# Raw-Bass GNN layer for 3125 nodes and 53125 sorted edges: windowed scatter by one-hot matmul, pipelined gathers and a general fallback path

A Trainium2 kernel in raw Bass, reviewed for correctness before it was run.

## The reference

~~~python
import numpy as np
import jax
import jax.numpy as jnp
def _softmax(x, axis=-1):
    return jax.nn.softmax(x, axis=axis)
def _gelu(x):
    return jax.nn.gelu(x, approximate=True)
def _silu(x):
    return jax.nn.silu(x)
def _sigmoid(x):
    return jax.nn.sigmoid(x)
def _layernorm(x, axis=-1, eps=1e-05):
    m = jnp.mean(x, axis=axis, keepdims=True)
    v = jnp.var(x, axis=axis, keepdims=True)
    return (x - m) / jnp.sqrt(v + eps)
def _scatter_add(tgt, idx, src, axis=0):
    return tgt.at[idx].add(src)
def _segment_sum(src, seg, n):
    return jax.ops.segment_sum(src, seg, n)
kernel_name = 'mk_gnn_preln_d1_gnn_r32_5732be'
def setup_inputs(seed: int=0):
    np.random.seed(seed)
    _w = jnp.asarray
    def _rec_inputs():
        import jax
        import jax.numpy as jnp
        _gk = jax.random.key(seed)
        x = -8.776e-05 + 1 * jax.random.normal(jax.random.fold_in(_gk, 1), (3125, 256), jnp.float32)
        _s = jax.random.randint(jax.random.fold_in(_gk, 2), (25000,), 0, 3125, jnp.int32)
        _d = jax.random.randint(jax.random.fold_in(_gk, 3), (25000,), 0, 3125, jnp.int32)
        _loop = jnp.arange(3125, dtype=jnp.int32)
        src = jnp.concatenate([_s, _d, _loop])
        dst = jnp.concatenate([_d, _s, _loop])
        _o = jnp.argsort(dst, stable=True)
        src = src[_o]
        dst = dst[_o]
        edge_attr_10 = jax.random.uniform(jax.random.fold_in(_gk, 13), (53125, 10), jnp.float32, 0.0, 1)
        edge_attr_4 = 0.000924777 + 0.999162 * jax.random.normal(jax.random.fold_in(_gk, 14), (53125, 4), jnp.float32)
        node_vec1 = jax.random.uniform(jax.random.fold_in(_gk, 15), (3125, 1), jnp.float32, 0.0, 1)
        return (x, src, dst, edge_attr_10, edge_attr_4, node_vec1)
    x, src, dst, edge_attr_10, edge_attr_4, node_vec1 = _rec_inputs()
    def _L0_gnn_setup():
        import jax, jax.numpy as jnp
        import numpy as np
        import math
        N_NODES = 625
        N_EDGES = 10000
        MUL = 64
        N_BASIS = 10
        N_HID = 100
        W_NUMEL = 4 * MUL
        def _split(x):
            s = x[..., :MUL]
            v = x[..., MUL:].reshape(x.shape[:-1] + (MUL, 3))
            return (s, v)
        def _fctp(s, v, W0, W1, attr, fan_in):
            inv = 1.0 / math.sqrt(fan_in)
            o0 = jnp.einsum('nu,uk->nk', s, W0) * attr * inv
            o1 = jnp.einsum('num,uk->nkm', v, W1) * attr[..., None] * inv
            return (o0, o1)
        key = jax.random.key(seed)
        ks = jax.random.split(key, 16)
        node_input = jax.random.normal(ks[0], (N_NODES, 4 * MUL), dtype=jnp.float32)
        node_attr = jnp.ones((N_NODES, 1), dtype=jnp.float32)
        node_deg = jax.random.randint(ks[1], (N_NODES, 1), 1, 33).astype(jnp.float32)
        edge_src = jax.random.randint(ks[2], (N_EDGES,), 0, N_NODES)
        edge_dst = jax.random.randint(ks[3], (N_EDGES,), 0, N_NODES)
        edge_attr = jax.random.normal(ks[4], (N_EDGES, 4), dtype=jnp.float32)
        edge_length_embedded = jax.random.uniform(ks[5], (N_EDGES, N_BASIS), dtype=jnp.float32)
        W_li0 = jax.random.normal(ks[6], (MUL, MUL), dtype=jnp.float32)
        W_li1 = jax.random.normal(ks[7], (MUL, MUL), dtype=jnp.float32)
        W_lm0 = jax.random.normal(ks[8], (MUL, MUL), dtype=jnp.float32)
        W_lm1 = jax.random.normal(ks[9], (MUL, MUL), dtype=jnp.float32)
        W_mlp1 = jax.random.normal(ks[10], (N_BASIS, N_HID), dtype=jnp.float32)
        W_mlp2 = jax.random.normal(ks[11], (N_HID, W_NUMEL), dtype=jnp.float32)
        W_lo0 = jax.random.normal(ks[12], (2 * MUL, MUL), dtype=jnp.float32)
        W_lo1 = jax.random.normal(ks[13], (2 * MUL, MUL), dtype=jnp.float32)
        return dict(node_input=node_input, node_attr=node_attr, node_deg=node_deg, edge_attr=edge_attr, edge_length_embedded=edge_length_embedded, W_li0=W_li0, W_li1=W_li1, W_lm0=W_lm0, W_lm1=W_lm1, W_mlp1=W_mlp1, W_mlp2=W_mlp2, W_lo0=W_lo0, W_lo1=W_lo1, edge_src=edge_src, edge_dst=edge_dst)
    _L0_gnn_all = _L0_gnn_setup()
    _L0_gnn_in = {k: v for k, v in _L0_gnn_all.items() if k in ('W_li0', 'W_li1', 'W_lm0', 'W_lm1', 'W_mlp1', 'W_mlp2', 'W_lo0', 'W_lo1')}
    del _L0_gnn_all
    return {'x': x, 'src': src, 'dst': dst, 'edge_attr_10': edge_attr_10, 'edge_attr_4': edge_attr_4, 'node_vec1': node_vec1, 'L0_gnn_W_li0': _L0_gnn_in['W_li0'], 'L0_gnn_W_li1': _L0_gnn_in['W_li1'], 'L0_gnn_W_lm0': _L0_gnn_in['W_lm0'], 'L0_gnn_W_lm1': _L0_gnn_in['W_lm1'], 'L0_gnn_W_mlp1': _L0_gnn_in['W_mlp1'], 'L0_gnn_W_mlp2': _L0_gnn_in['W_mlp2'], 'L0_gnn_W_lo0': _L0_gnn_in['W_lo0'], 'L0_gnn_W_lo1': _L0_gnn_in['W_lo1']}
def reference(x, src, dst, edge_attr_10, edge_attr_4, node_vec1, L0_gnn_W_li0, L0_gnn_W_li1, L0_gnn_W_lm0, L0_gnn_W_lm1, L0_gnn_W_mlp1, L0_gnn_W_mlp2, L0_gnn_W_lo0, L0_gnn_W_lo1):
    import jax
    import jax.numpy as jnp
    def _L0_gnn_ref(node_input, node_attr, node_deg, edge_attr, edge_length_embedded, W_li0, W_li1, W_lm0, W_lm1, W_mlp1, W_mlp2, W_lo0, W_lo1, edge_src, edge_dst):
        import jax, jax.numpy as jnp
        import numpy as np
        import math
        N_NODES = 625
        N_EDGES = 10000
        MUL = 64
        N_BASIS = 10
        N_HID = 100
        W_NUMEL = 4 * MUL
        def _split(x):
            s = x[..., :MUL]
            v = x[..., MUL:].reshape(x.shape[:-1] + (MUL, 3))
            return (s, v)
        def _fctp(s, v, W0, W1, attr, fan_in):
            inv = 1.0 / math.sqrt(fan_in)
            o0 = jnp.einsum('nu,uk->nk', s, W0) * attr * inv
            o1 = jnp.einsum('num,uk->nkm', v, W1) * attr[..., None] * inv
            return (o0, o1)
        N = node_input.shape[0]
        x0, x1 = _split(node_input)
        f0, f1 = _fctp(x0, x1, W_li0, W_li1, node_attr, MUL)
        deg_isqrt = 1.0 / jnp.sqrt(node_deg)
        f0 = f0 * deg_isqrt
        f1 = f1 * deg_isqrt[..., None]
        m0, m1 = _fctp(x0, x1, W_lm0, W_lm1, node_attr, MUL)
        h = jax.nn.silu(edge_length_embedded @ W_mlp1 / math.sqrt(N_BASIS))
        ew = h @ W_mlp2 / math.sqrt(N_HID)
        wa, wb, wc, wd = (ew[:, :MUL], ew[:, MUL:2 * MUL], ew[:, 2 * MUL:3 * MUL], ew[:, 3 * MUL:])
        g0 = f0[edge_src]
        g1 = f1[edge_src]
        y0 = edge_attr[:, 0]
        y1 = edge_attr[:, 1:4]
        m0a = wa * g0 * y0[:, None]
        m0b = wb * jnp.einsum('eum,em->eu', g1, y1) / math.sqrt(3.0)
        m1a = wc[:, :, None] * g0[:, :, None] * y1[:, None, :]
        m1b = wd[:, :, None] * g1 * y0[:, None, None]
        s_mid = jax.ops.segment_sum(jnp.concatenate([m0a, m0b], axis=1), edge_dst, num_segments=N)
        v_mid = jax.ops.segment_sum(jnp.concatenate([m1a, m1b], axis=1), edge_dst, num_segments=N)
        s_mid = s_mid * deg_isqrt
        v_mid = v_mid * deg_isqrt[..., None]
        o0, o1 = _fctp(s_mid, v_mid, W_lo0, W_lo1, node_attr, 2 * MUL)
        c_s, c_x = (math.sin(math.pi / 8), math.cos(math.pi / 8))
        out0 = c_s * m0 + c_x * o0
        out1 = c_s * m1 + c_x * o1
        return jnp.concatenate([out0, out1.reshape(N, 3 * MUL)], axis=1)
    deg = jnp.maximum(jax.ops.segment_sum(jnp.ones(dst.shape, jnp.float32), dst, num_segments=3125), 1.0)
    h = jnp.maximum(_layernorm(x, axis=-1), 0.0)
    x = x + _L0_gnn_ref(h, node_vec1, deg[:, None], edge_attr_4, edge_attr_10, L0_gnn_W_li0, L0_gnn_W_li1, L0_gnn_W_lm0, L0_gnn_W_lm1, L0_gnn_W_mlp1, L0_gnn_W_mlp2, L0_gnn_W_lo0, L0_gnn_W_lo1, src, dst)
    return x
_drawn_inputs = setup_inputs
def setup_inputs(seed=0):
    import zlib
    import numpy as np
    out = dict(_drawn_inputs(seed))
    spreads = {}
    factors = {'edge_attr_10': 6.221,
     'edge_attr_4': 2.882,
     'L0_gnn_W_li0': 3.881,
     'L0_gnn_W_li1': 4.391,
     'L0_gnn_W_mlp1': 2.767,
     'L0_gnn_W_mlp2': 2.934,
     'L0_gnn_W_lo0': 5.569,
     'L0_gnn_W_lo1': 3.324,
     'L0_gnn_W_lm0': 43.349,
     'L0_gnn_W_lm1': 24.156}
    for name, (base, spread) in spreads.items():
        noise = np.random.default_rng([zlib.crc32(name.encode()), seed]).standard_normal(out[name].shape)
        drawn = base * np.exp(spread * noise) if base else spread * noise
        out[name] = jnp.asarray(drawn.astype(out[name].dtype))
    for name, factor in factors.items():
        out[name] = (out[name] * factor).astype(out[name].dtype)
    return out
~~~

## The kernel

A first version; none has passed the check yet.

The kernel runs the whole layer in one launch: layernorm and ReLU, the input projections, a per-edge MLP, messages, a segment sum over sorted destinations, and the output projection with its residual. Because the destinations are sorted, each 128-edge tile is expected to fall in a 16-node window, so messages are reduced by one-hot matmuls and added into an SBUF accumulator at a base held in a register. A flag computed on the device picks a slower general path if any tile leaves its window. All engines are ordered by hand with counted semaphores, and one arena is shared by the degree one-hots, the accumulator, the projected rows, the gathered rows and the products.

~~~python
import math
from contextlib import ExitStack
import concourse.bass as bass
from concourse import mybir
NODES, EDGES, MUL, BASIS, HID = 3125, 53125, 64, 10, 100
P = 128
WIDTH = 4 * MUL
NT = -(-NODES // P)
NODES_PAD = NT * P
BODY = 16
ET = -(-EDGES // (P * BODY)) * BODY
EDGES_PAD = ET * P
ET_FULL = EDGES // P
LAST_EDGES = EDGES - ET_FULL * P
ITERS = ET // BODY
HALF = BODY // 2
WIN = 16
LO = 64
HI = 50
GROUPS = 5
BLOCKS = 9
SLOTS = HALF
EPS = 1e-5
C_S, C_X = math.sin(math.pi / 8), math.cos(math.pi / 8)
def gnn_layer(nc, x_nodes, src_t, dst_t, el_t, edge_y, attr_t, w_li0, w_li1, w_lm0, w_lm1, w_mlp1, w_mlp2,
              w_lo0, w_lo1, out):
    f32, bf16, i32 = mybir.dt.float32, mybir.dt.bfloat16, mybir.dt.int32
    ALU, ACT, AX = mybir.AluOpType, mybir.ActivationFunctionType, mybir.AxisListType
    ctx = ExitStack()
    with ctx:
        def sb(name, shape, dt=f32):
            return ctx.enter_context(nc.sbuf_tensor(name, shape, dt))
        def sem(name):
            return ctx.enter_context(nc.semaphore(name))
        table = nc.dram_tensor("table", (NODES_PAD, WIDTH), f32, kind="Internal").ap()
        ACC = GROUPS * NODES_PAD
        arena = sb("arena", [P, (LO + HI) * ET // 2])
        onehot = arena[:, 0:(LO + HI) * ET // 2].bitcast(bf16).rearrange("p (j t) -> p j t", t=ET)
        acc = arena[:, 0:ACC].rearrange("p (g n) -> p g n", g=GROUPS)
        f_rows = arena[:, ACC:ACC + NT * WIDTH].rearrange("p (t f) -> p t f", t=NT)
        g_rows = arena[:, ACC:ACC + SLOTS * WIDTH].rearrange("p (s f) -> p s f", s=SLOTS)
        at = ACC + SLOTS * WIDTH
        XB = 2
        prods = arena[:, at:at + XB * 2 * BLOCKS * MUL].rearrange("p (s t b u) -> p s t b u", s=XB, t=2, b=BLOCKS)
        x_sb = sb("x_sb", [P, NT, WIDTH])
        hT = sb("hT", [P, NT, WIDTH])
        stats = sb("stats", [P, NT, 6])
        mean_var = sb("mean_var", [P, NT, 2])
        std = sb("std", [P, NT])
        rstd = sb("rstd", [P, NT])
        shift = sb("shift", [P, NT])
        normed = sb("normed", [P, 4, WIDTH])
        ident = sb("ident", [P, P])
        ones = sb("ones", [P, P])
        iota = sb("iota", [P, P])
        attr = sb("attr", [P, NT])
        deg = sb("deg", [P, NT])
        sdeg = sb("sdeg", [P, NT])
        isq = sb("isq", [P, NT])
        c_f = sb("c_f", [P, NT])
        c_m = sb("c_m", [P, NT])
        c_o = sb("c_o", [P, NT])
        a8 = sb("a8", [P, NT])
        src_i = sb("src_i", [P, ET], i32)
        dst_i = sb("dst_i", [P, ET], i32)
        hi_i = sb("hi_i", [P, ET], i32)
        lo_i = sb("lo_i", [P, ET], i32)
        hi_b = sb("hi_b", [P, ET], bf16)
        lo_b = sb("lo_b", [P, ET], bf16)
        dst_f = sb("dst_f", [P, ET])
        rel = sb("rel", [P, ET])
        below = sb("below", [P, ET])
        outside = sb("outside", [P, ET])
        any_out = sb("any_out", [P, 1])
        flag = sb("flag", [1, 1], i32)
        bases = sb("bases", [1, ET + 2 + BODY], i32)
        y_sb = sb("y_sb", [P, ET, 4])
        li_a = sb("li_a", [P, P])
        li_b = sb("li_b", [P, P])
        lm_a = sb("lm_a", [P, P])
        lm_b = sb("lm_b", [P, P])
        lo_w = sb("lo_w", [P, 4, P])
        twice = sb("twice", [LO, 2 * LO])
        hist = sb("hist", [LO, HI])
        w1 = sb("w1", [BASIS, HID])
        w2_raw = sb("w2_raw", [HID, WIDTH])
        w2 = sb("w2", [HID, WIDTH])
        idx = sb("idx", [P, 2, HALF], i32)
        el = sb("el", [BASIS, 2, HALF * P])
        hid = sb("hid", [HID, 2, 4 * P])
        oh = sb("oh", [P, 2, HALF, WIN])
        sel = sb("sel", [P, 2, HALF, 4, WIN])
        o_sb = sb("o_sb", [P, 4, WIDTH])
        slow_sel = sb("slow_sel", [P, 4, P])
        slow_dst = sb("slow_dst", [P, 1])
        bank = [ctx.enter_context(nc.psum_tensor(f"bank{i}", [P, 512], f32)) for i in range(8)]
        hist_ps = bank[0][0:LO, 0:HI]
        deg_ps = bank[0][:, 128:128 + HI]
        out_ps = bank[0][0:1, 64:65]
        base_ps = bank[1][:, 0:ET]
        hid_ps = bank[0:2]
        ew_ps = [b[:, :].rearrange("p (t f) -> p t f", t=2) for b in bank[2:6]]
        msg_ps = [b[:, 0:2 * GROUPS * WIN].rearrange("p (t g j) -> p t g j", t=2, g=GROUPS) for b in bank[6:8]]
        zeroed = sem("zeroed")
        consts = sem("consts")
        dst_in, src_in, y_in, attr_in, w_in = (sem(n) for n in ("dst_in", "src_in", "y_in", "attr_in", "w_in"))
        x_in = [sem(f"x_in{c}") for c in range(5)]
        v_step = sem("v_step")
        base_mm, hist_mm, out_mm = sem("base_mm"), sem("hist_mm"), sem("out_mm")
        hist_ready, deg_mm = sem("hist_ready"), sem("deg_mm")
        dstf_ready, onehots_ready, anyout_ready = sem("dstf_ready"), sem("onehots_ready"), sem("anyout_ready")
        stats_ready, std_ready, normed_ready = sem("stats_ready"), sem("std_ready"), sem("normed_ready")
        trans_done, hT_ready, f_done, f_scaled = sem("trans_done"), sem("hT_ready"), sem("f_done"), sem("f_scaled")
        m_done, res_done = sem("m_done"), sem("res_done")
        deg_ready, sdeg_ready, cf_ready = sem("deg_ready"), sem("sdeg_ready"), sem("cf_ready")
        flag_ready, w2_ready, acc_zeroed, bases_ready = (sem(n) for n in ("flag_ready", "w2_ready", "acc_zeroed", "bases_ready"))
        table_out = sem("table_out")
        acc_ready = sem("acc_ready")
        fin_mm, fin_done = sem("fin_mm"), sem("fin_done")
        o_out = [sem(f"o_out{i}") for i in range(4)]
        el_ready = [sem(f"el_ready{b}") for b in range(2)]
        gathered = [sem(f"gathered{s}") for s in range(SLOTS)]
        idx_ready, hid_mm, silu_done, ew_mm = sem("idx_ready"), sem("hid_mm"), sem("silu_done"), sem("ew_mm")
        prod_done, msg_mm, add_done, oh_done, sel_ready = (sem(n) for n in ("prod_done", "msg_mm", "add_done", "oh_done", "sel_ready"))
        g_el, g_idx, g_row, g_hid, g_silu, g_ew, g_prod, g_sel, g_msg, g_add, g_chain = (
            sem("g_" + n) for n in ("el", "idx", "row", "hid", "silu", "ew", "prod", "sel", "msg", "add", "chain"))
        block = ctx.enter_context(nc.Block())
        NW = 18
        def flagged(eng):
            eng.wait_ge(flag_ready, 1)
            return eng.value_load(flag[0:1, 0:1], min_val=0, max_val=1)
        @block.sync
        def _(sp):
            sp.dma_start(dst_i[:, :], dst_t).then_inc(dst_in, 16)
            x_v = x_nodes.rearrange("(t p) f -> p t f", p=P)
            for c in range(5):
                sp.dma_start(x_sb[:, 5 * c:5 * c + 5, :], x_v[:, 5 * c:5 * c + 5, :]).then_inc(x_in[c], 16)
            sp.dma_start(src_i[:, :], src_t).then_inc(src_in, 16)
            sp.dma_start(y_sb[:, :, :], edge_y.rearrange("p (t k) -> p t k", k=4)).then_inc(y_in, 16)
            t_v = table.rearrange("(t p) f -> p t f", p=P)
            for c in range(5):
                sp.wait_ge(f_scaled, 5 * c + 5)
                sp.dma_start(t_v[:, 5 * c:5 * c + 5, :], f_rows[:, 5 * c:5 * c + 5, :]).then_inc(table_out, 16)
            def load_el(i, b):
                sp.dma_start(el[:, b, :], el_t[:, bass.ds((i * 2 + b) * HALF * P, HALF * P)]).then_inc(el_ready[b], 16)
            fl = flagged(sp)
            with sp.If(fl == 0):
                load_el(0, 0)
                load_el(0, 1)
                with sp.Fori(1, ITERS) as i:
                    for b in range(2):
                        sp.wait_ge(hid_mm, i * 4 + (2 * b - 2))
                        load_el(i, b)
            with sp.Else():
                with sp.Fori(0, ET) as t:
                    sp.wait_ge(g_hid, t)
                    sp.dma_start(el[:, 0, 0:P], el_t[:, bass.ds(t * P, P)]).then_inc(g_el, 16)
            o_v = out.rearrange("(t p) f -> t p f", p=P)
            for t in range(NT):
                sp.wait_ge(fin_done, t + 1)
                sp.dma_start(o_v[t, :, :], o_sb[:, t % 4, :]).then_inc(o_out[t % 4], 16)
            for s in range(4):
                sp.wait_ge(o_out[s], 16 * len(range(s, NT, 4)))
        @block.gpsimd
        def _(pool):
            for w in (li_a, li_b, lm_a, lm_b):
                nc.gpsimd.memset(w[:, :], 0.0).then_inc(zeroed, 1)
            nc.gpsimd.memset(lo_w[:, :, :], 0.0).then_inc(zeroed, 1)
            nc.gpsimd.memset(ones[:, :], 1.0).then_inc(consts, 1)
            nc.gpsimd.iota(iota[:, :], pattern=[[1, P]], base=0, channel_multiplier=0,
                           allow_small_or_imprecise_dtypes=True).then_inc(consts, 1)
            nc.gpsimd.memset(ident[:, :], 0.0).then_inc(consts, 1)
            pool.wait_ge(consts, 3)
            nc.gpsimd.affine_select(out=ident[:, :], in_=ident[:, :], compare_op=ALU.not_equal, fill=1.0, base=0,
                                    pattern=[[-1, P]], channel_multiplier=1).then_inc(consts, 1)
            pool.wait_ge(consts, 4)
            for h in range(2):
                nc.gpsimd.tensor_copy(twice[:, h * LO:h * LO + LO], ident[0:LO, 0:LO]).then_inc(consts, 1)
            pool.wait_ge(hist_mm, 1)
            nc.gpsimd.memset(acc, 0.0).then_inc(acc_zeroed, 1)
            pool.wait_ge(src_in, 16)
            fl = flagged(pool)
            def copy_idx(i, b):
                nc.gpsimd.tensor_copy(idx[:, b, :], src_i[:, bass.ds((i * 2 + b) * HALF, HALF)]).then_inc(idx_ready, 1)
            def body(i, first):
                for k in range(BODY):
                    b = k // HALF
                    if k % HALF == 0:
                        copy_idx(i, b)
                    pool.wait_ge(table_out, 5 * 16)
                    if k % HALF == 0:
                        pool.wait_ge(idx_ready, i * 2 + (b + 1))
                    if not (first and k < SLOTS):
                        pool.wait_ge(prod_done, i * (BODY // 2) + ((k - SLOTS) // 2 + 1))
                    nc.gpsimd.indirect_dma_start(
                        g_rows[:, k % SLOTS, :], None, table[:, :],
                        bass.IndirectOffsetOnAxis(idx[:, b, k % HALF:k % HALF + 1], 0)).then_inc(gathered[k % SLOTS], 16)
            with pool.If(fl == 0):
                body(0, True)
                with pool.Fori(1, ITERS) as i:
                    body(i, False)
            with pool.Else():
                with pool.Fori(0, ET) as t:
                    pool.wait_ge(g_prod, t)
                    nc.gpsimd.tensor_copy(idx[:, 0, 0:1], src_i[:, bass.ds(t, 1)]).then_inc(g_idx, 1)
                    pool.wait_ge(table_out, 5 * 16)
                    pool.wait_ge(g_idx, t + 1)
                    nc.gpsimd.indirect_dma_start(g_rows[:, 0, :], None, table[:, :],
                                                 bass.IndirectOffsetOnAxis(idx[:, 0, 0:1], 0)).then_inc(g_row, 16)
        @block.tensor
        def _(pe):
            pe.wait_ge(consts, 6)
            pe.wait_ge(dstf_ready, 1)
            nc.tensor.matmul(base_ps, ones[0:1, :], dst_f[0:1, :], start=True, stop=True).then_inc(base_mm, 1)
            pe.wait_ge(onehots_ready, 1)
            for t in range(ET_FULL + 1):
                n = P if t < ET_FULL else LAST_EDGES
                last = nc.tensor.matmul(hist_ps, onehot[0:n, 0:LO, t], onehot[0:n, LO:LO + HI, t],
                                        start=(t == 0), stop=(t == ET_FULL))
            last.then_inc(hist_mm, 1)
            pe.wait_ge(hist_ready, 1)
            nc.tensor.matmul(deg_ps, twice[:, :], hist[:, :], start=True, stop=True).then_inc(deg_mm, 1)
            pe.wait_ge(w_in, NW * 16)
            def transposes(t):
                pe.wait_ge(normed_ready, t + 1)
                if t >= 2:
                    pe.wait_ge(hT_ready, t - 1)
                for h in range(2):
                    last = nc.tensor.transpose(bank[6 + t % 2][:, h * P:h * P + P],
                                               normed[:, t % 4, h * P:h * P + P], ident[:, :])
                last.then_inc(trans_done, 1)
            def project(t, banks, wa, wb, freed, done):
                if t >= 2:
                    pe.wait_ge(freed, t - 1)
                for h, w in enumerate((wa, wb)):
                    last = nc.tensor.matmul(banks[t % 2][:, h * P:h * P + P], hT[:, t, h * P:h * P + P], w[:, :],
                                            start=True, stop=True)
                last.then_inc(done, 1)
            for t in range(NT + 2):
                if t < NT:
                    transposes(t)
                if t >= 2:
                    pe.wait_ge(hT_ready, t - 1)
                    project(t - 2, bank[2:4], li_a, li_b, f_scaled, f_done)
            pe.wait_ge(anyout_ready, 1)
            nc.tensor.matmul(out_ps, any_out[:, :], ones[:, 0:1], start=True, stop=True).then_inc(out_mm, 1)
            for t in range(NT):
                project(t, bank[4:6], lm_a, lm_b, res_done, m_done)
            fl = flagged(pe)
            pe.wait_ge(w2_ready, 1)
            def hidden(i, c):
                b = c // 2
                if c % 2 == 0:
                    pe.wait_ge(el_ready[b], i * 16 + 16)
                if not (isinstance(i, int) and 4 * i + c < 2):
                    pe.wait_ge(silu_done, i * 4 + (c - 1))
                nc.tensor.matmul(hid_ps[c % 2][0:HID, :], w1[:, :], el[:, b, (c % 2) * 512:(c % 2) * 512 + 512],
                                 start=True, stop=True).then_inc(hid_mm, 1)
            def edge_weights(i, q):
                g = q // 2
                if q % 2 == 0:
                    pe.wait_ge(silu_done, i * 4 + (g + 1))
                if not (isinstance(i, int) and 8 * i + q < 4):
                    pe.wait_ge(prod_done, i * 8 + (q - 3))
                for tt in range(2):
                    e0 = (q % 2) * 2 * P + tt * P
                    last = nc.tensor.matmul(ew_ps[q % 4][:, tt, :], hid[:, g % 2, e0:e0 + P], w2[:, :],
                                            start=True, stop=True)
                last.then_inc(ew_mm, 1)
            def messages(i, q):
                pe.wait_ge(prod_done, i * 8 + (q + 1))
                if q % 4 == 0:
                    pe.wait_ge(sel_ready, i * 2 + (q // 4 + 1))
                if not (isinstance(i, int) and 8 * i + q < 2):
                    pe.wait_ge(add_done, i * 16 + 2 * (q - 1))
                for tt in range(2):
                    T = 2 * q + tt
                    pr = prods[:, q % 2, tt, :, :].rearrange("p b u -> p (b u)")
                    s = sel[:, (T // HALF) % 2, T % HALF, :, :]
                    for n, (block, m, k, g) in enumerate(MESSAGES):
                        last = nc.tensor.matmul(msg_ps[q % 2][0:m, tt, g, :], pr[:, block * MUL:block * MUL + m], s[:, k, :],
                                                start=True, stop=True)
                last.then_inc(msg_mm, 1)
            def body(i):
                for c in range(4):
                    hidden(i, c)
                    for q in (2 * c - 2, 2 * c - 1):
                        if not (isinstance(i, int) and q < 0):
                            edge_weights(*at_pair(i, q))
                        if not (isinstance(i, int) and q < 1):
                            messages(*at_pair(i, q - 1))
            with pe.If(fl == 0):
                body(0)
                with pe.Fori(1, ITERS) as i:
                    body(i)
                edge_weights(ITERS - 1, 6)
                messages(ITERS - 1, 5)
                edge_weights(ITERS - 1, 7)
                messages(ITERS - 1, 6)
                messages(ITERS - 1, 7)
            with pe.Else():
                with pe.Fori(0, ET) as t:
                    pe.wait_ge(g_el, t * 16 + 16)
                    nc.tensor.matmul(hid_ps[0][0:HID, 0:P], w1[:, :], el[:, 0, 0:P],
                                     start=True, stop=True).then_inc(g_hid, 1)
                    pe.wait_ge(g_silu, t + 1)
                    nc.tensor.matmul(ew_ps[0][:, 0, :], hid[:, 0, 0:P], w2[:, :], start=True, stop=True).then_inc(g_ew, 1)
                    pe.wait_ge(acc_zeroed, 1)
                    pe.wait_ge(g_prod, t + 1)
                    with pe.Fori(0, NT) as w:
                        pe.wait_ge(g_sel, t * NT + w + 1)
                        pr = prods[:, 0, 0, :, :].rearrange("p b u -> p (b u)")
                        for block, m, k, g in GENERAL:
                            into = bank[6][0:m, g * P:g * P + P] if g < 4 else bank[7][0:m, 0:P]
                            last = nc.tensor.matmul(into, pr[:, block * MUL:block * MUL + m], slow_sel[:, k, :],
                                                    start=True, stop=True)
                        last.then_inc(g_msg, 1)
            pe.wait_ge(acc_ready, 1)
            for t in range(NT):
                o_ps = bank[t % 4]
                if t >= 4:
                    pe.wait_ge(fin_done, t - 3)
                cols = o_ps[:, 0:WIDTH].rearrange("p (j u) -> p j u", j=4)
                for n, (g, w, j) in enumerate(((0, 0, slice(0, 2)), (3, 1, slice(2, 4)), (1, 2, slice(0, 2)),
                                               (2, 3, slice(0, 3, 2)), (4, 2, slice(0, 4, 3)))):
                    last = nc.tensor.matmul(cols[:, j, :], acc[:, g, t * P:t * P + P],
                                            lo_w[:, w, :].rearrange("p (j u) -> p j u", j=2),
                                            start=(n == 0), stop=(n == GROUPS - 1))
                last.then_inc(fin_mm, 1)
        @block.scalar
        def _(act):
            act.dma_start(attr[:, :], attr_t).then_inc(attr_in, 16)
            act.dma_start(w1[:, :], w_mlp1).then_inc(w_in, 16)
            act.dma_start(w2_raw[:, :], w_mlp2).then_inc(w_in, 16)
            act.wait_ge(zeroed, 5)
            A, B = slice(0, MUL), slice(MUL, P)
            act.dma_start(li_a[A, A], w_li0).then_inc(w_in, 16)
            act.dma_start(li_a[B, B], w_li1).then_inc(w_in, 16)
            act.dma_start(li_b[A, A], w_li1).then_inc(w_in, 16)
            act.dma_start(li_b[B, B], w_li1).then_inc(w_in, 16)
            act.dma_start(lm_a[A, A], w_lm0).then_inc(w_in, 16)
            act.dma_start(lm_a[B, B], w_lm1).then_inc(w_in, 16)
            act.dma_start(lm_b[A, A], w_lm1).then_inc(w_in, 16)
            act.dma_start(lm_b[B, B], w_lm1).then_inc(w_in, 16)
            act.dma_start(lo_w[A, 0, A], w_lo0[0:MUL, :]).then_inc(w_in, 16)
            act.dma_start(lo_w[B, 0, B], w_lo1[MUL:P, :]).then_inc(w_in, 16)
            act.dma_start(lo_w[A, 1, A], w_lo1[MUL:P, :]).then_inc(w_in, 16)
            act.dma_start(lo_w[B, 1, B], w_lo1[MUL:P, :]).then_inc(w_in, 16)
            act.dma_start(lo_w[A, 2, A], w_lo0[MUL:P, :]).then_inc(w_in, 16)
            act.dma_start(lo_w[B, 2, B], w_lo1[0:MUL, :]).then_inc(w_in, 16)
            act.dma_start(lo_w[A, 3, B], w_lo1[0:MUL, :]).then_inc(w_in, 16)
            act.dma_start(lo_w[B, 3, A], w_lo0[MUL:P, :]).then_inc(w_in, 16)
            act.wait_ge(stats_ready, 1)
            nc.scalar.activation(std[:, :], mean_var[:, :, 1], ACT.Sqrt).then_inc(std_ready, 1)
            act.wait_ge(deg_ready, 1)
            nc.scalar.activation(sdeg[:, :], deg[:, :], ACT.Sqrt).then_inc(sdeg_ready, 1)
            for t in range(NT + 2):
                if t < NT:
                    act.wait_ge(trans_done, t + 1)
                    nc.scalar.activation(hT[:, t, :], bank[6 + t % 2][:, 0:WIDTH], ACT.Relu).then_inc(hT_ready, 1)
                if t == 1:
                    act.wait_ge(cf_ready, 1)
                if t >= 2:
                    act.wait_ge(f_done, t - 1)
                    nc.scalar.activation(f_rows[:, t - 2, :], bank[2 + t % 2][:, 0:WIDTH], ACT.Copy,
                                         scale=c_f[:, t - 2:t - 1]).then_inc(f_scaled, 1)
            fl = flagged(act)
            def silu(i, c):
                act.wait_ge(hid_mm, i * 4 + (c + 1))
                if not (isinstance(i, int) and 4 * i + c < 2):
                    act.wait_ge(ew_mm, i * 8 + (2 * c - 2))
                nc.scalar.activation(hid[:, c % 2, :], hid_ps[c % 2][0:HID, :], ACT.Silu,
                                     scale=1.0 / math.sqrt(BASIS)).then_inc(silu_done, 1)
            with act.If(fl == 0):
                for c in range(4):
                    silu(0, c)
                with act.Fori(1, ITERS) as i:
                    for c in range(4):
                        silu(i, c)
            with act.Else():
                with act.Fori(0, ET) as t:
                    act.wait_ge(g_hid, t + 1)
                    act.wait_ge(g_ew, t)
                    nc.scalar.activation(hid[:, 0, 0:P], hid_ps[0][0:HID, 0:P], ACT.Silu,
                                         scale=1.0 / math.sqrt(BASIS)).then_inc(g_silu, 1)
        @block.vector
        def _(dve):
            chain = [0]
            def link(ins):
                chain[0] += 1
                ins.then_inc(v_step, 1)
                dve.wait_ge(v_step, chain[0])
            dve.wait_ge(dst_in, 16)
            nc.vector.tensor_copy(dst_f[:, :], dst_i[:, :]).then_inc(dstf_ready, 1)
            nc.vector.tensor_scalar(hi_i[:, :], dst_i[:, :], 6, None, ALU.arith_shift_right)
            link(nc.vector.tensor_scalar(lo_i[:, :], dst_i[:, :], LO - 1, None, ALU.bitwise_and))
            nc.vector.tensor_copy(lo_b[:, :], lo_i[:, :])
            link(nc.vector.tensor_copy(hi_b[:, :], hi_i[:, :]))
            for j in range(LO):
                nc.vector.tensor_scalar(onehot[:, j, :], lo_b[:, :], float(j), None, ALU.is_equal)
            for j in range(HI):
                last = nc.vector.tensor_scalar(onehot[:, LO + j, :], hi_b[:, :], float(j), None, ALU.is_equal)
            last.then_inc(onehots_ready, 1)
            for t in range(NT):
                if t % 5 == 0:
                    dve.wait_ge(x_in[t // 5], 16)
                last = nc.vector.bn_stats(stats[:, t, :], x_sb[:, t, :])
            link(last)
            for t in range(NT):
                last = nc.vector.bn_aggr(mean_var[:, t, :], stats[:, t, :])
            link(last)
            nc.vector.tensor_scalar(mean_var[:, :, 1], mean_var[:, :, 1], EPS, None, ALU.add).then_inc(stats_ready, 1)
            dve.wait_ge(std_ready, 1)
            link(nc.vector.reciprocal(rstd[:, :], std[:, :]))
            link(nc.vector.scalar_tensor_tensor(shift[:, :], mean_var[:, :, 0], -1.0, rstd[:, :], ALU.mult, ALU.mult))
            def normalise(t):
                if t >= 4:
                    dve.wait_ge(trans_done, t - 3)
                nc.vector.tensor_scalar(normed[:, t % 4, :], x_sb[:, t, :], rstd[:, t:t + 1], shift[:, t:t + 1],
                                        ALU.mult, ALU.add).then_inc(normed_ready, 1)
            for t in range(4):
                normalise(t)
            link(nc.vector.memset(deg[:, :], 1.0))
            dve.wait_ge(hist_mm, 1)
            nc.vector.tensor_copy(hist[:, :], hist_ps).then_inc(hist_ready, 1)
            dve.wait_ge(deg_mm, 1)
            pairs = deg_ps.rearrange("p (t r) -> p t r", r=2)
            nc.vector.tensor_scalar(deg[0:MUL, 0:NT], pairs[0:MUL, 0:NT, 0], 1.0, None, ALU.max)
            nc.vector.tensor_scalar(deg[MUL:P, 0:NT], pairs[MUL:P, 0:NT, 1], 1.0, None, ALU.max).then_inc(deg_ready, 1)
            dve.wait_ge(attr_in, 16)
            dve.wait_ge(sdeg_ready, 1)
            nc.vector.tensor_scalar(a8[:, :], attr[:, :], 1.0 / math.sqrt(MUL), None, ALU.mult)
            link(nc.vector.reciprocal(isq[:, :], sdeg[:, :]))
            nc.vector.tensor_tensor(c_f[:, :], a8[:, :], isq[:, :], ALU.mult).then_inc(cf_ready, 1)
            nc.vector.tensor_scalar(c_m[:, :], a8[:, :], C_S, None, ALU.mult)
            dve.wait_ge(cf_ready, 1)
            link(nc.vector.tensor_scalar(c_o[:, :], c_f[:, :], C_X * math.sqrt(MUL) / math.sqrt(2 * MUL), None, ALU.mult))
            for t in range(4, 12):
                normalise(t)
            dve.wait_ge(base_mm, 1)
            link(nc.vector.tensor_tensor(rel[:, :], dst_f[:, :], base_ps, ALU.subtract))
            nc.vector.memset(outside[:, :], 0.0)
            link(nc.vector.tensor_scalar(below[:, :], rel[:, :], 0.0, None, ALU.is_lt))
            for n, cols in ((P, slice(0, ET_FULL)), (LAST_EDGES, slice(ET_FULL, ET_FULL + 1))):
                last = nc.vector.scalar_tensor_tensor(outside[0:n, cols], rel[0:n, cols], WIN - 0.5, below[0:n, cols],
                                                      ALU.is_gt, ALU.add)
            link(last)
            nc.vector.reduce_max(any_out[:, :], outside[:, :], AX.X).then_inc(anyout_ready, 1)
            nc.vector.memset(bases[:, :], 0)
            dve.wait_ge(v_step, chain[0])
            link(nc.vector.memset(bases[:, 0:1], 0))
            nc.vector.tensor_copy(bases[0:1, 2:2 + ET], dst_i[0:1, :]).then_inc(bases_ready, 1)
            dve.wait_ge(w_in, NW * 16)
            k = 1.0 / math.sqrt(HID)
            for n, (o, s) in enumerate(((0, k), (2, k), (3, k), (1, k / math.sqrt(3.0)))):
                last = nc.vector.tensor_scalar(w2[:, n * MUL:(n + 1) * MUL], w2_raw[:, o * MUL:(o + 1) * MUL], s, None, ALU.mult)
            last.then_inc(w2_ready, 1)
            for t in range(12, NT):
                normalise(t)
            dve.wait_ge(out_mm, 1)
            nc.vector.tensor_scalar(flag[:, :], out_ps, 1.0, None, ALU.min).then_inc(flag_ready, 1)
            for t in range(NT):
                dve.wait_ge(m_done, t + 1)
                nc.vector.scalar_tensor_tensor(x_sb[:, t, :], bank[4 + t % 2][:, 0:WIDTH], c_m[:, t:t + 1], x_sb[:, t, :],
                                               ALU.mult, ALU.add).then_inc(res_done, 1)
            fl = flagged(dve)
            dve.wait_ge(y_in, 16)
            dve.wait_ge(consts, 4)
            dve.wait_ge(acc_zeroed, 1)
            dve.wait_ge(bases_ready, 1)
            def select(i, b):
                T0 = (i * 2 + b) * HALF
                n = [P, HALF, WIN]
                nc.vector.tensor_tensor(oh[:, b, :, :], iota[:, 0:WIN].unsqueeze(1).broadcast_to(n),
                                        rel[:, bass.ds(T0, HALF)].unsqueeze(2).broadcast_to(n),
                                        ALU.is_equal).then_inc(oh_done, 1)
                if not (isinstance(i, int) and i == 0):
                    dve.wait_ge(msg_mm, i * 8 + 4 * (b - 1))
                dve.wait_ge(oh_done, i * 2 + (b + 1))
                n = [P, HALF, 4, WIN]
                nc.vector.tensor_tensor(sel[:, b, :, :, :], oh[:, b, :, :].unsqueeze(2).broadcast_to(n),
                                        y_sb[:, bass.ds(T0, HALF), :].unsqueeze(3).broadcast_to(n),
                                        ALU.mult).then_inc(sel_ready, 1)
            def products(i, q):
                dve.wait_ge(ew_mm, i * 8 + (q + 1))
                for s in ((2 * q) % SLOTS, (2 * q + 1) % SLOTS):
                    dve.wait_ge(gathered[s], i * 32 + 16 * (q // 4 + 1))
                if not (isinstance(i, int) and 8 * i + q < XB):
                    dve.wait_ge(msg_mm, i * 8 + (q + 1 - XB))
                multiply(prods[:, q % XB], ew_ps[q % 4], (2 * q) % SLOTS, 2).then_inc(prod_done, 1)
            def multiply(pr, ew, s0, tiles):
                g0 = g_rows[:, s0:s0 + tiles, 0:MUL]
                n = [P, tiles, 2, MUL]
                nc.vector.tensor_tensor(pr[:, 0:tiles, 0:6:5, :], ew[:, 0:tiles, 0:2 * MUL].rearrange("p t (b u) -> p t b u", b=2),
                                        g0.unsqueeze(2).broadcast_to(n), ALU.mult)
                g1 = g_rows[:, s0:s0 + tiles, MUL:].rearrange("p t (m u) -> p t m u", m=3)
                n = [P, tiles, 3, MUL]
                for w, blocks in ((2, slice(1, 4)), (3, slice(4, 9, 2))):
                    last = nc.vector.tensor_tensor(pr[:, 0:tiles, blocks, :],
                                                   ew[:, 0:tiles, w * MUL:(w + 1) * MUL].unsqueeze(2).broadcast_to(n),
                                                   g1, ALU.mult)
                return last
            def adds(i, q, base):
                dve.wait_ge(msg_mm, i * 8 + (q + 1))
                for tt in range(2):
                    T = 2 * q + tt
                    if not (isinstance(i, int) and 16 * i + T < 1):
                        dve.wait_ge(add_done, i * 16 + T)
                    win = acc[:, :, bass.ds(base[tt], WIN)]
                    nc.vector.tensor_tensor(win, win, msg_ps[q % 2][:, tt, :, :], ALU.add).then_inc(add_done, 1)
            base_regs = [dve.alloc_register(f"base_{k}") for k in range(BODY)]
            def load_bases(at, n):
                regs = base_regs[0:n]
                dve.load(regs, bases[0:1, at if isinstance(at, slice) else bass.ds(at, n)])
                return [dve.snap(r, min_val=0, max_val=NODES - 1) for r in regs]
            def body(i):
                base = load_bases(i * BODY, BODY)
                for q in range(8):
                    if q % 4 == 0:
                        select(i, q // 4)
                    products(i, q)
                    if not (isinstance(i, int) and q == 0):
                        adds(*at_pair(i, q - 1), base[2 * q:2 * q + 2])
            with dve.If(fl == 0):
                body(0)
                with dve.Fori(1, ITERS) as i:
                    body(i)
                adds(ITERS - 1, 7, load_bases(ITERS * BODY, 2))
                dve.wait_ge(add_done, ET)
                nc.vector.memset(any_out[:, :], 0.0).then_inc(acc_ready, 1)
            with dve.Else():
                with dve.Fori(0, ET) as t:
                    dve.wait_ge(g_ew, t + 1)
                    dve.wait_ge(g_row, t * 16 + 16)
                    multiply(prods[:, 0], ew_ps[0], 0, 1).then_inc(g_prod, 1)
                    nc.vector.tensor_copy(slow_dst[:, :], dst_f[:, bass.ds(t, 1)]).then_inc(g_chain, 1)
                    with dve.Fori(0, NT) as w:
                        done = t * NT + w
                        dve.wait_ge(g_chain, done + t + 1)
                        for k in range(4):
                            last = nc.vector.tensor_scalar(slow_sel[:, k, :], iota[:, :], slow_dst[:, 0:1],
                                                           y_sb[:, bass.ds(t, 1), k], ALU.is_equal, ALU.mult)
                        last.then_inc(g_sel, 1)
                        dve.wait_ge(g_sel, done + 1)
                        nc.vector.tensor_scalar(slow_dst[:, :], slow_dst[:, :], float(-P), None, ALU.add).then_inc(g_chain, 1)
                        dve.wait_ge(g_msg, done + 1)
                        win = acc[:, 0:4, bass.ds(w * P, P)]
                        nc.vector.tensor_tensor(win, win, bank[6][:, :].rearrange("p (g n) -> p g n", g=4), ALU.add)
                        win = acc[:, 4, bass.ds(w * P, P)]
                        nc.vector.tensor_tensor(win, win, bank[7][:, 0:P], ALU.add).then_inc(g_add, 1)
                        dve.wait_ge(g_add, done + 1)
                nc.vector.memset(any_out[:, :], 0.0).then_inc(acc_ready, 1)
            for t in range(NT):
                dve.wait_ge(fin_mm, t + 1)
                if t >= 4:
                    dve.wait_ge(o_out[t % 4], 16 * (t // 4))
                nc.vector.scalar_tensor_tensor(o_sb[:, t % 4, :], bank[t % 4][:, 0:WIDTH], c_o[:, t:t + 1], x_sb[:, t, :],
                                               ALU.mult, ALU.add).then_inc(fin_done, 1)
MESSAGES = ((0, P, slice(0, 1), slice(0, 1)), (4, P, slice(1, 4, 2), slice(1, 5, 3)), (5, P, slice(2, 3), slice(2, 3)),
            (2, P, slice(0, 1), slice(3, 4)), (8, MUL, slice(3, 4), slice(4, 5)))
GENERAL = ((0, P, 0, 0), (4, P, 1, 1), (4, P, 3, 4), (5, P, 2, 2), (2, P, 0, 3), (8, MUL, 3, 4))
def at_pair(i, q):
    return (i - 1, q + 8) if q < 0 else (i, q)
def kernel(x, src, dst, edge_attr_10, edge_attr_4, node_vec1, L0_gnn_W_li0, L0_gnn_W_li1, L0_gnn_W_lm0, L0_gnn_W_lm1,
           L0_gnn_W_mlp1, L0_gnn_W_mlp2, L0_gnn_W_lo0, L0_gnn_W_lo1):
    import numpy as np
    import concourse.bacc as bacc
    from concourse.bass_utils import run_bass_kernel_spmd
    def padded(a, rows):
        out = np.zeros((rows,) + a.shape[1:], a.dtype)
        out[:a.shape[0]] = a
        return out
    x, src, dst = np.asarray(x), np.asarray(src), np.asarray(dst)
    nodes = np.concatenate([x[:, :MUL], x[:, MUL:].reshape(NODES, MUL, 3).transpose(0, 2, 1).reshape(NODES, 3 * MUL)], axis=1)
    arrays = {
        "in_x": padded(nodes, NODES_PAD),
        "in_src": np.ascontiguousarray(padded(src, EDGES_PAD).reshape(ET, P).T),
        "in_dst": np.ascontiguousarray(padded(dst, EDGES_PAD).reshape(ET, P).T),
        "in_el": np.ascontiguousarray(padded(np.asarray(edge_attr_10), EDGES_PAD).T),
        "in_y": np.ascontiguousarray(padded(np.asarray(edge_attr_4), EDGES_PAD).reshape(ET, P, 4).transpose(1, 0, 2).reshape(P, ET * 4)),
        "in_attr": np.ascontiguousarray(padded(np.asarray(node_vec1), NODES_PAD).reshape(NT, P).T),
        "in_li0": np.asarray(L0_gnn_W_li0), "in_li1": np.asarray(L0_gnn_W_li1),
        "in_lm0": np.asarray(L0_gnn_W_lm0), "in_lm1": np.asarray(L0_gnn_W_lm1),
        "in_mlp1": np.asarray(L0_gnn_W_mlp1), "in_mlp2": np.asarray(L0_gnn_W_mlp2),
        "in_lo0": np.asarray(L0_gnn_W_lo0), "in_lo1": np.asarray(L0_gnn_W_lo1),
    }
    nc = bacc.Bacc("TRN2", target_bir_lowering=False, num_devices=1)
    args = [nc.dram_tensor(n, a.shape, mybir.dt.from_np(a.dtype), kind="ExternalInput").ap() for n, a in arrays.items()]
    out = nc.dram_tensor("out_nodes", (NODES_PAD, WIDTH), mybir.dt.float32, kind="ExternalOutput").ap()
    gnn_layer(nc, *args, out)
    r = run_bass_kernel_spmd(nc, [arrays], core_ids=[0])
    got = np.asarray(r.results[0]["out_nodes"])[:NODES]
    vec = got[:, MUL:].reshape(NODES, 3, MUL).transpose(0, 2, 1).reshape(NODES, 3 * MUL)
    return np.concatenate([got[:, :MUL], vec], axis=1)
~~~

## The check

The check is the build for the chip, then a run in the instruction-level simulator with its race detector on. The run must end, and the outputs must be finite and agree with the reference within bounds. The ways it can end:

A. it passes
B. a data race: two accesses to the same memory (SBUF, PSUM or DRAM) that nothing orders, a PSUM bank conflict among them
C. a semaphore race: a wait that different increments can meet, or an increment or clear that is not ordered with a wait and can change what the wait sees
D. deadlock or hang: instructions wait on each other for ever, whether the build finds the cycle, the simulator stops, or the run times out
E. NaN or inf turns up in an output or on the way
F. wrong values: finite, but they differ from the reference by more than the check allows
G. a read of memory that was never written or still holds another tile's data, or an access out of bounds
H. the build refuses the kernel: no space, an operand or instruction that the hardware rules do not allow, or a check of the builder such as low-precision accumulation
I. the chip stops the program with an error

## The review, before the run

**Space.** The SBUF tensors sum to about 207.8 KB per partition, against roughly 213 KB usable, and `arena` alone takes 94,848 bytes. All eight PSUM banks are used and no matmul output crosses a bank.

**Arena reuse.** `acc` covers floats 0..16000, `f_rows` ends at 22400, and `g_rows` and `prods` end at 20352, all below 23712.
- The accumulator memset waits on `hist_mm`, so the one-hots are dead by then.
- Gathers wait on `table_out` at 80, so the five DMAs reading `f_rows` have landed. `prods` follows through `gathered`.
- Block 7 of `prods` is never written and never read.

**Edge-loop counts.**
- `el`: SP waits for `hid_mm` at 4i+2b-2, exactly the previous use of that half.
- `hid`: ACT waits for `ew_mm` at 8i+2c-2. Correct.
- `ew_ps`: `prod_done` at 8i+q-3, four banks. Correct.
- `msg_ps`: `add_done` at 16i+2(q-1), two banks. Correct.
- `sel`: `msg_mm` at 8i+4(b-1). Correct.
- `g_rows`: for k=0 the wait is 8i-3, which is pair 8i-4. Correct.
- `idx`: the `prod_done` waits at k=15 and k=7 cover the earlier gathers before each half is rewritten.
- `w_in`: 18 DMAs against `NW = 18`.
- PE's skewed order and its tail issue every pair once. Walking bodies 0 and 1 across PE, ACT, DVE, Pool and SP finds no cycle.

**Bank handover.** `ew` into banks 2 and 3 follows ACT's last `f_rows` copy through `silu_done`. Bank 4 is rewritten only after `messages(0, 0)` has waited on `prod_done`, which follows DVE's residual loop. Banks 0 and 1 are clear before `flag_ready`.

**Layout and mathematics.** The `w2` reorder (wa, wc, wd, wb/√3), the block order, `MESSAGES` and the four `lo_w` slices reproduce m0a, m0b, m1a and m1b. Group 4's unwanted lower half is overwritten by block 8. In the final accumulation, `start=(n == 0)` clears the written bits of the whole bank (the Trainium skill, PSUM page), so columns 2:4 are overwritten rather than summed. Padded edges have a negative `rel` and select nothing. Mean degree is 17, so the 16-node window holds and the flag should be 0.

**Bases.** Column offset 2 matches the one-pair lag of `adds`. The tail load reads columns 416..417. Column 1 is covered by the full memset.

**Same-engine order on DVE.** The Trainium skill's VectorE page warns that the drain between two Vector operations is not a visibility fence. The code treats Vector hazards strictly. It links `memset(deg[:, :], 1.0)` before the overwrite, places the `outside` memset ahead of a linked operation, and waits on `g_sel` before rewriting `slow_dst`. One place differs:

`nc.vector.memset(bases[:, :], 0)`
`dve.wait_ge(v_step, chain[0])`
`link(nc.vector.memset(bases[:, 0:1], 0))`

The first memset carries no increment. `chain[0]` is still the count already waited for by the previous `link`, so the wait is met at once. The second memset therefore writes column 0 while the first, over 434 columns including column 0, has no ordered completion. That is a write-after-write on `bases[0, 0]` with nothing between the two.

The following `tensor_copy` into columns 2 onward is safe, because the linked second memset completes after the first. Both memsets store 0, so values cannot suffer; only the race detector would object. If it accepts in-order writes from one engine, this passes.

**Other doubts.** Builder limits on 16 loaded registers plus their snaps, and the register-addressed scalar pointer `y_sb[:, bass.ds(t, 1), k]` in the fallback, cannot be settled from the code. Numerics are fp32 throughout, and the bf16 one-hots are exact.

The least trusted place is the pair of memsets on `bases`.

A 0.34, B 0.43, C 0.03, D 0.03, E 0.01, F 0.04, G 0.02, H 0.09, I 0.01

Forecast: B

## The result

The version failed with a data race.

~~~text
RaceCondition: Single-core race (core 0)
WRITE(bases) without proper synchronization with prior op WRITE(bases) which is DVE instruction #200, but this WRITE is only synchronized with DVE instructions through #198.
Prior Instruction I-2113 : DVE Memset out=[dt.int32@bases_set:[[434, 1], [1, 434]]] mode=Const constant=0 
Current Instruction I-2115 : DVE Memset wait:S[v_step]>=12 out=[dt.int32@bases_set:[[434, 1], [1, 1]]] mode=Const constant=0  update:S[v_step]++1
~~~

## The repair

A later version passed the same check. Against the failing version:

~~~diff
--- before.py
+++ after.py
@@ -180,6 +180,12 @@
             nc.gpsimd.memset(acc, 0.0).then_inc(acc_zeroed, 1)
             pool.wait_ge(src_in, 16)
             fl = flagged(pool)
+            counts = [pool.alloc_register(f"count_{n}") for n in range(2)]
+            def value(v, n):
+                if isinstance(v, int):
+                    return v
+                pool.reg_mov(counts[n], v)
+                return counts[n]
             def copy_idx(i, b):
                 nc.gpsimd.tensor_copy(idx[:, b, :], src_i[:, bass.ds((i * 2 + b) * HALF, HALF)]).then_inc(idx_ready, 1)
             def body(i, first):
@@ -187,11 +193,13 @@
                     b = k // HALF
                     if k % HALF == 0:
                         copy_idx(i, b)
+                    copied = value(i * 2 + (b + 1), 0)
+                    used = value(i * (BODY // 2) + ((k - SLOTS) // 2 + 1), 1)
                     pool.wait_ge(table_out, 5 * 16)
                     if k % HALF == 0:
-                        pool.wait_ge(idx_ready, i * 2 + (b + 1))
+                        pool.wait_ge(idx_ready, copied)
                     if not (first and k < SLOTS):
-                        pool.wait_ge(prod_done, i * (BODY // 2) + ((k - SLOTS) // 2 + 1))
+                        pool.wait_ge(prod_done, used)
                     nc.gpsimd.indirect_dma_start(
                         g_rows[:, k % SLOTS, :], None, table[:, :],
                         bass.IndirectOffsetOnAxis(idx[:, b, k % HALF:k % HALF + 1], 0)).then_inc(gathered[k % SLOTS], 16)
@@ -203,8 +211,9 @@
                 with pool.Fori(0, ET) as t:
                     pool.wait_ge(g_prod, t)
                     nc.gpsimd.tensor_copy(idx[:, 0, 0:1], src_i[:, bass.ds(t, 1)]).then_inc(g_idx, 1)
+                    copied = value(t + 1, 0)
                     pool.wait_ge(table_out, 5 * 16)
-                    pool.wait_ge(g_idx, t + 1)
+                    pool.wait_ge(g_idx, copied)
                     nc.gpsimd.indirect_dma_start(g_rows[:, 0, :], None, table[:, :],
                                                  bass.IndirectOffsetOnAxis(idx[:, 0, 0:1], 0)).then_inc(g_row, 16)
         @block.tensor
@@ -446,9 +455,7 @@
                                                       ALU.is_gt, ALU.add)
             link(last)
             nc.vector.reduce_max(any_out[:, :], outside[:, :], AX.X).then_inc(anyout_ready, 1)
-            nc.vector.memset(bases[:, :], 0)
-            dve.wait_ge(v_step, chain[0])
-            link(nc.vector.memset(bases[:, 0:1], 0))
+            link(nc.vector.memset(bases[:, :], 0))
             nc.vector.tensor_copy(bases[0:1, 2:2 + ET], dst_i[0:1, :]).then_inc(bases_ready, 1)
             dve.wait_ge(w_in, NW * 16)
             k = 1.0 / math.sqrt(HID)
~~~

## Which parts matter

Each of these was run through the same check:

- only the part of the repair at lines 183 to 183 (from `def copy_idx(i, b):`) of the failing version: failed with a data race, as before
- only the part of the repair at lines 449 to 451 (from `nc.vector.memset(bases[:, :], 0)`) of the failing version: passed the check

## Why

The fault is in three lines of the Vector program:

`nc.vector.memset(bases[:, :], 0)`
`dve.wait_ge(v_step, chain[0])`
`link(nc.vector.memset(bases[:, 0:1], 0))`

The first memset writes all 434 columns of `bases` and increments nothing. The second writes column 0 again. The wait between them looks like an ordering step, but it cannot see the first memset.

`link` raises `chain[0]` by one, attaches an increment of `v_step` to its instruction and waits for the new count. Twelve calls precede these lines: `lo_i`, `hi_b`, the last `bn_stats`, the last `bn_aggr`, `rstd`, `shift`, the `deg` memset, `isq`, `c_o`, `rel`, `below` and the last write of `outside`. So `chain[0]` is 12, and the twelfth `link` has already waited for 12. The extra wait repeats that condition, and the message shows it as `wait:S[v_step]>=12` on the second memset.

The instruction numbers agree.
- Through the end of the `bn_aggr` loop there are 5 setup operations, 64 + 50 one-hot operations, 25 `bn_stats` and 25 `bn_aggr`, or 169.
- The epsilon add, `rstd`, `shift` and four `normalise` calls bring the count to 176.
- The `deg` memset, the `hist` copy, two `deg` writes, `a8`, `isq`, `c_f`, `c_m` and `c_o` bring it to 185.
- Eight more `normalise` calls give 193.
- `rel`, the `outside` memset, `below` and the two writes of `outside` are 194 to 198.
- `reduce_max` is 199, and the full memset of `bases` is 200.

The increment that reaches 12 belongs to #198. The second memset is therefore ordered only through #198, while #200 wrote the same column. That is the message: a write of `bases` against a prior write of `bases`. The detector does not take issue order on the Vector engine as ordering between these two overlapping writes.

The part of the repair that removes the fault replaces the three lines with

`link(nc.vector.memset(bases[:, :], 0))`

Run alone, it passed. It is a cure and not a silencer, because the unordered second write no longer exists. Column 0 is still zero, since the full memset covers it. The memset now carries the increment, so the following `tensor_copy` into columns 2 onward waits for the memset's own completion. Keeping both memsets and linking the first should also order them, but that was not run; the second write would remain redundant.

The other hunks are on the Pool engine. They add `counts` and `value`, and pass some semaphore thresholds through registers. The hunk that adds the helper, run alone, failed with a data race as before. The hunks that use the helper were not run on their own. They are not needed for this check, because the `bases` hunk passes without them.

The evidence does not settle why the Pool lines were added, nor whether they change anything a run could observe. No run shown exercises the two memsets on a chip.

## On a chip

Probably only the checker objects to the reported pair, because both memsets store the constant 0 and column 0 holds 0 in either order. This rests on the code; the Trainium skill's VectorE page measures stale same-engine reads after writes, not two overlapping writes, and no chip run is shown.

## The review in hindsight

The review forecast B and named the exact lines. The deciding step was to evaluate the wait rather than accept its presence: "`chain[0]` is still the count already waited for by the previous `link`, so the wait is met at once." From there the overlap on column 0 followed directly. It also judged correctly that the later `tensor_copy` was ordered by the linked memset; the message counts order "through" an instruction, so a completion of the second memset covers the first as well, although no run tested that copy apart from the reported pair.

It kept a large share for A because of the sentence "If it accepts in-order writes from one engine, this passes." The code offered a hint against that reading. The surrounding Vector code links or separates overlapping writes, such as the `deg` memset before its overwrite and the `outside` memset before `below`, as the review itself observed.

The review's use of the skill page is accurate as a general warning, but the page's measurements concern a read after a write, while this hazard is a write after a write. Counting the `link` calls to 12 would have made the stale threshold concrete.

## What to carry to other kernels

For every wait placed between two instructions, name the instruction whose increment first satisfies it. If that instruction precedes the producer, the wait does not order the producer's access. Two overlapping writes from the Vector engine with no counted completion between them were refused by this race detector, even though they store the same constant. Before adding a wait for a second write, check whether the first already leaves the same value in those bytes; here dropping the redundant write and linking the first was enough to pass.
